# Expert ids packed six to a word, loaded once per job and decoded with register shifts on the Activation, Tensor and Vector engines

A Trainium2 kernel in raw Bass, reviewed for correctness before it was run.

## The reference

~~~python
import numpy as np
import jax
import jax.numpy as jnp
def _softmax(x, axis=-1):
    return jax.nn.softmax(x, axis=axis)
def _gelu(x):
    return jax.nn.gelu(x, approximate=True)
def _silu(x):
    return jax.nn.silu(x)
def _sigmoid(x):
    return jax.nn.sigmoid(x)
def _layernorm(x, axis=-1, eps=1e-05):
    m = jnp.mean(x, axis=axis, keepdims=True)
    v = jnp.var(x, axis=axis, keepdims=True)
    return (x - m) / jnp.sqrt(v + eps)
def _scatter_add(tgt, idx, src, axis=0):
    return tgt.at[idx].add(src)
def _segment_sum(src, seg, n):
    return jax.ops.segment_sum(src, seg, n)
kernel_name = 'mk_hybrid_d1_jaxref_r8_7ec2b7'
def setup_inputs(seed: int=0):
    np.random.seed(seed)
    _w = jnp.asarray
    def _L0_attn_a_setup():
        import jax, jax.numpy as jnp
        import numpy as np
        N_SCALES = 11
        D4 = [0.4829629131445341, 0.8365163037378079, 0.2241438680420134, -0.1294095225512604]
        B, N, D, H = (4, 256, 128, 16)
        HD = D // H
        def _shift(t, offset):
            return jnp.pad(t, ((0, 0), (0, 0), (offset, 0), (0, 0)))[:, :, :t.shape[2], :]
        key = jax.random.key(seed)
        ks = jax.random.split(key, 10)
        s = 0.02
        return {'x': jax.random.normal(ks[0], (B, N, D), jnp.float32), 'W_qkv': jax.random.normal(ks[1], (3 * D, D), jnp.float32) * s, 'b_qkv': jnp.zeros((3 * D,), jnp.float32), 'W_out': jax.random.normal(ks[2], (D, D), jnp.float32) * s, 'b_out': jnp.zeros((D,), jnp.float32), 'W_gate': jax.random.normal(ks[3], (D, D), jnp.float32) * s, 'b_gate': jnp.full((D,), 2.0, jnp.float32), 'scale_gain': jnp.zeros((N_SCALES, H), jnp.float32), 'W_qscale': jax.random.normal(ks[4], (N_SCALES, HD), jnp.float32) * 0.01, 'identity_bypass': jnp.full((H,), -4.0, jnp.float32)}
    _L0_attn_a_in = _L0_attn_a_setup()
    def _L0_attn_b_setup():
        import jax, jax.numpy as jnp
        import numpy as np
        LN_EPS = 1e-05
        key = jax.random.key(seed)
        ks = jax.random.split(key, 4)
        B_, S, D = (32, 128, 128)
        return {'x': jax.random.normal(ks[0], (B_, S, D), dtype=jnp.float32), 'A': jax.random.normal(ks[1], (D, D), dtype=jnp.float32) * 0.01, 'B': jax.random.normal(ks[2], (D, D), dtype=jnp.float32) * 0.01, 'C': jax.random.normal(ks[3], (D, D), dtype=jnp.float32) * 0.01, 'gamma': jnp.ones((D,), dtype=jnp.float32), 'beta': jnp.zeros((D,), dtype=jnp.float32)}
    _L0_attn_b_in = _L0_attn_b_setup()
    def _L0_ffn_setup():
        import jax, jax.numpy as jnp
        import numpy as np
        DIM, HIDDEN, E = (128, 512, 8)
        B, L = (2, 256)
        key = jax.random.key(seed)
        ks = jax.random.split(key, 6)
        s_in = 1.0 / np.sqrt(DIM)
        s_h = 1.0 / np.sqrt(HIDDEN)
        return {'x': jax.random.normal(ks[0], (B, L, DIM), dtype=jnp.float32), 'Wg': jax.random.uniform(ks[1], (E, DIM), jnp.float32, -s_in, s_in), 'W1': jax.random.uniform(ks[2], (E, DIM, HIDDEN), jnp.float32, -s_in, s_in), 'b1': jax.random.uniform(ks[3], (E, HIDDEN), jnp.float32, -s_in, s_in), 'W2': jax.random.uniform(ks[4], (E, HIDDEN, DIM), jnp.float32, -s_h, s_h), 'b2': jax.random.uniform(ks[5], (E, DIM), jnp.float32, -s_h, s_h)}
    _L0_ffn_in = _L0_ffn_setup()
    _d = {'L0_attn_a_x': _L0_attn_a_in['x'], 'L0_attn_a_W_qkv': _L0_attn_a_in['W_qkv'], 'L0_attn_a_b_qkv': _L0_attn_a_in['b_qkv'], 'L0_attn_a_W_out': _L0_attn_a_in['W_out'], 'L0_attn_a_b_out': _L0_attn_a_in['b_out'], 'L0_attn_a_W_gate': _L0_attn_a_in['W_gate'], 'L0_attn_a_b_gate': _L0_attn_a_in['b_gate'], 'L0_attn_a_scale_gain': _L0_attn_a_in['scale_gain'], 'L0_attn_a_W_qscale': _L0_attn_a_in['W_qscale'], 'L0_attn_a_identity_bypass': _L0_attn_a_in['identity_bypass'], 'L0_attn_b_A': _L0_attn_b_in['A'], 'L0_attn_b_B': _L0_attn_b_in['B'], 'L0_attn_b_C': _L0_attn_b_in['C'], 'L0_attn_b_gamma': _L0_attn_b_in['gamma'], 'L0_attn_b_beta': _L0_attn_b_in['beta'], 'L0_ffn_Wg': _L0_ffn_in['Wg'], 'L0_ffn_W1': _L0_ffn_in['W1'], 'L0_ffn_b1': _L0_ffn_in['b1'], 'L0_ffn_W2': _L0_ffn_in['W2'], 'L0_ffn_b2': _L0_ffn_in['b2']}
    _x0 = _d['L0_attn_a_x']
    _d['L0_attn_a_x'] = jax.random.normal(jax.random.fold_in(jax.random.key(seed), 1), (16, 512, 128), dtype=_x0.dtype)
    del _x0
    return _d
def reference(L0_attn_a_x, L0_attn_a_W_qkv, L0_attn_a_b_qkv, L0_attn_a_W_out, L0_attn_a_b_out, L0_attn_a_W_gate, L0_attn_a_b_gate, L0_attn_a_scale_gain, L0_attn_a_W_qscale, L0_attn_a_identity_bypass, L0_attn_b_A, L0_attn_b_B, L0_attn_b_C, L0_attn_b_gamma, L0_attn_b_beta, L0_ffn_Wg, L0_ffn_W1, L0_ffn_b1, L0_ffn_W2, L0_ffn_b2):
    def _L0_attn_a_ref(x, W_qkv, b_qkv, W_out, b_out, W_gate, b_gate, scale_gain, W_qscale, identity_bypass):
        import jax, jax.numpy as jnp
        import numpy as np
        N_SCALES = 11
        D4 = [0.4829629131445341, 0.8365163037378079, 0.2241438680420134, -0.1294095225512604]
        B, N, D, H = (4, 256, 128, 16)
        HD = D // H
        def _shift(t, offset):
            return jnp.pad(t, ((0, 0), (0, 0), (offset, 0), (0, 0)))[:, :, :t.shape[2], :]
        Bx, Nx, Dx = x.shape
        qkv = x @ W_qkv.T + b_qkv
        q, k, v = jnp.split(qkv, 3, axis=-1)
        q = q.reshape(Bx, Nx, H, HD).transpose(0, 2, 1, 3)
        k = k.reshape(Bx, Nx, H, HD).transpose(0, 2, 1, 3)
        v = v.reshape(Bx, Nx, H, HD).transpose(0, 2, 1, 3)
        q_offset = jnp.einsum('bhnd,sd->bhns', q, W_qscale)
        prior = scale_gain.T[None, :, None, :]
        gains = jax.nn.softmax(q_offset + prior, axis=-1)
        out = jnp.zeros_like(q)
        for j in range(N_SCALES):
            d = 1 << j
            g_j = gains[:, :, :, j:j + 1]
            for tau, h_coef in enumerate(D4):
                offset = d * tau
                if offset >= Nx:
                    continue
                k_s = k if offset == 0 else _shift(k, offset)
                v_s = v if offset == 0 else _shift(v, offset)
                qk = jnp.sum(q * k_s, axis=-1, keepdims=True)
                out = out + g_j * h_coef * qk * v_s
        bypass = jax.nn.softplus(identity_bypass)[None, :, None, None]
        local_qk = jnp.sum(q * k, axis=-1, keepdims=True)
        out = out + bypass * local_qk * v
        gathered = out.transpose(0, 2, 1, 3).reshape(Bx, Nx, Dx)
        gate = jax.nn.sigmoid(x @ W_gate.T + b_gate)
        return gathered * gate @ W_out.T + b_out
    def _L0_attn_b_ref(x, A, B, C, gamma, beta):
        import jax, jax.numpy as jnp
        import numpy as np
        LN_EPS = 1e-05
        batch, seq_len, d = x.shape
        xb = jnp.einsum('bsd,ed->sbe', x, B)
        def step(h, xb_t):
            h = jnp.tanh(h @ A.T + xb_t)
            y = h @ C.T
            return (h, y)
        h0 = jnp.zeros((batch, d), dtype=x.dtype)
        _, ys = jax.lax.scan(step, h0, xb)
        out = jnp.transpose(ys, (1, 0, 2)) + x
        mu = jnp.mean(out, axis=-1, keepdims=True)
        var = jnp.mean(jnp.square(out - mu), axis=-1, keepdims=True)
        return (out - mu) * jax.lax.rsqrt(var + LN_EPS) * gamma + beta
    def _L0_ffn_ref(x, Wg, W1, b1, W2, b2):
        import jax, jax.numpy as jnp
        import numpy as np
        DIM, HIDDEN, E = (128, 512, 8)
        B, L = (2, 256)
        gate_logits = jnp.einsum('bld,ed->ble', x, Wg)
        top1 = jnp.argmax(gate_logits, axis=-1)
        out = jnp.zeros_like(x)
        for e in range(E):
            mask = (top1 == e)[..., None]
            h = jax.nn.gelu(jnp.einsum('bld,dh->blh', x, W1[e]) + b1[e], approximate=False)
            y = jnp.einsum('blh,hd->bld', h, W2[e]) + b2[e]
            out = jnp.where(mask, y, out)
        return out
    x = L0_attn_a_x
    x = x + _L0_attn_a_ref(_layernorm(x, axis=-1), L0_attn_a_W_qkv, L0_attn_a_b_qkv, L0_attn_a_W_out, L0_attn_a_b_out, L0_attn_a_W_gate, L0_attn_a_b_gate, L0_attn_a_scale_gain, L0_attn_a_W_qscale, L0_attn_a_identity_bypass)
    x = x + _L0_ffn_ref(_layernorm(x, axis=-1), L0_ffn_Wg, L0_ffn_W1, L0_ffn_b1, L0_ffn_W2, L0_ffn_b2)
    x = x + _L0_attn_b_ref(_layernorm(x, axis=-1), L0_attn_b_A, L0_attn_b_B, L0_attn_b_C, L0_attn_b_gamma, L0_attn_b_beta)
    x = x + _L0_ffn_ref(_layernorm(x, axis=-1), L0_ffn_Wg, L0_ffn_W1, L0_ffn_b1, L0_ffn_W2, L0_ffn_b2)
    return x
_drawn_inputs = setup_inputs
def setup_inputs(seed=0):
    import zlib
    import numpy as np
    out = dict(_drawn_inputs(seed))
    spreads = {'L0_attn_a_b_qkv': (0.0, 0.443),
     'L0_attn_a_b_out': (0.0, 0.1),
     'L0_attn_a_b_gate': (2.0, 0.6),
     'L0_attn_a_scale_gain': (0.0, 0.8),
     'L0_attn_a_identity_bypass': (-4.0, 0.6),
     'L0_attn_b_gamma': (1.0, 0.2),
     'L0_attn_b_beta': (0.0, 0.1)}
    factors = {'L0_attn_a_W_qkv': 3.324,
     'L0_attn_a_W_out': 3.277,
     'L0_attn_a_W_gate': 8.0,
     'L0_attn_a_W_qscale': 8.0,
     'L0_attn_b_A': 8.0,
     'L0_attn_b_B': 4.987,
     'L0_attn_b_C': 5.377}
    for name, (base, spread) in spreads.items():
        noise = np.random.default_rng([zlib.crc32(name.encode()), seed]).standard_normal(out[name].shape)
        drawn = base * np.exp(spread * noise) if base else spread * noise
        out[name] = jnp.asarray(drawn.astype(out[name].dtype))
    for name, factor in factors.items():
        out[name] = (out[name] * factor).astype(out[name].dtype)
    return out
~~~

## The kernel before

This version passed the check below.

Parts that the change does not touch are left out, as marked.

~~~python
from collections import namedtuple
from contextlib import ExitStack
import numpy as np
import concourse.bass as bass
from concourse import mybir
F32 = mybir.dt.float32
F32R = mybir.dt.float32r
I32 = mybir.dt.int32
ACT = mybir.ActivationFunctionType
ALU = mybir.AluOpType
X_AXIS = mybir.AxisListType.X
ds = bass.ds
P = 128
NB, NT, D, H, NS, NE, NH = 16, 512, 128, 16, 11, 8, 512
HD = D // H
TILES = NB * NT // P
TT = P // NB
CT = 32
CW = CT * NB
TPC = CW // P
CHUNKS = NT // CT
GROUPS = 4
GT = TILES // GROUPS
GC = CHUNKS // GROUPS
JOBS = 2 * GROUPS
HALF = 12
ST = 2 * HALF
assert ST >= GT + NE - 1
HC = NH // P
RING = 6
EPS = 1e-5
D4 = [0.4829629131445341, 0.8365163037378079, 0.2241438680420134, -0.1294095225512604]
POW = [1 << m for m in range(9)]
TRI = [3 << m for m in range(8)]
PAD = 96 * NB
C_ID, C_UP, C_BLK, C_SEL = 0, 128, 256, 384
C_HM = C_SEL + 64
C_REV = C_HM + H
C_KT = C_REV + NE
C_SI = C_KT + GT
C_KEPT = C_SI + ST
C_ESEL = C_KEPT
C_ALL = C_ESEL + 8 * P
def constants():
    c = np.zeros((P, C_ALL), np.float32)
    k = np.arange(P)
    c[:, C_ID:C_ID + P] = np.eye(P)
    c[:, C_UP:C_UP + P] = k[:, None] < k[None, :]
    c[:, C_BLK:C_BLK + P] = k[:, None] // HD == k[None, :] // HD
    for s in range(2):
        c[:, C_SEL + 32 * s + 16 * s:C_SEL + 32 * s + 16 * s + H] = k[:, None] // HD == np.arange(H)[None, :]
    for m in range(8):
        c[:, C_ESEL + P * m:C_ESEL + P * m + P] = k[:, None] == H * m + k[None, :] // HD
    c[:, C_HM:C_HM + H] = k[:, None] // HD == np.arange(H)[None, :]
    c[:, C_REV:C_REV + NE] = NE - np.arange(NE)
    c[:, C_KT:C_KT + GT] = P * np.arange(GT)
    c[:, C_SI:C_SI + ST] = np.arange(ST)
    return c
class Steps:
    def __init__(self, eng, sem):
        self.eng, self.sem, self.base, self.n = eng, sem, 0, 0
    def enter(self, start, i, per):
        self.base, self.n = i * per + start, 0
    def leave(self, total):
        self.base, self.n = 0, total
    def done(self, ins):
        ins.then_inc(self.sem, 1)
        self.n += 1
    def wait(self):
        self.eng.wait_ge(self.sem, self.base + self.n)
def active(i):
    last = CT * (i + 1) - 1
    g0 = [m for m in range(8) if POW[m] <= last]
    g1 = [m for m in range(8) if TRI[m] <= last]
    return g0, g1, POW[8] <= last
def products_of(i):
    g0, g1, g2 = active(i)
    return 1 + len(g0) + len(g1) + int(g2)
RANGES = [(1, 2), (2, 3), (3, 4), (4, 6), (6, 8), (8, 12), (12, CHUNKS - 1)]
for _lo, _hi in RANGES:
    assert all(active(x) == active(_lo) for x in range(_lo, _hi))
PRODUCTS_BEFORE = [sum(products_of(x) for x in range(i)) for i in range(CHUNKS + 1)]
def chunk_of(slot, h):
    return None if slot.pair is None else 2 * slot.pair + h
Slot = namedtuple("Slot", "tiles prep gather pair")
SLOTS = [
    Slot(None, 0, None, None),
# ... lines 88 to 99 left out
PREP_STEPS = [14 + 4 * q for q in range(GC)]
LEAD = 3
PIECES = 5 * HALF
# ... lines 103 to 108 left out
def build(nc, a, consts, out):
    with ExitStack() as ctx:
        def sb(name, shape, dt=F32):
            return ctx.enter_context(nc.sbuf_tensor(name, shape, dt))
        def sem(name):
            return ctx.enter_context(nc.semaphore(name))
        xs = [nc.dram_tensor(f"sorted_x{f}", (ST * P, D), F32, kind="Internal").ap() for f in range(2)]
        ys = [nc.dram_tensor(f"sorted_y{f}", (ST * P, D), F32, kind="Internal").ap() for f in range(2)]
        X = sb("X", [P, TILES * D])
        XN = sb("XN", [P, TILES * D])
# ... lines 119 to 138 left out
        raw = sb("raw", [P, GT * 6])
        mean = sb("mean", [P, GT])
        rstd = sb("rstd", [P, GT])
        raw2 = sb("raw2", [P, TPC * 6])
        mean2 = sb("mean2", [P, TPC])
        rstd2 = sb("rstd2", [P, TPC])
        raw3 = sb("raw3", [P, TPC * 6])
        mean3 = sb("mean3", [P, TPC])
        rstd3 = sb("rstd3", [P, TPC])
        mom = sb("mom", [P, 5 * GT])
        slot_i = sb("slot_i", [P, JOBS * GT], I32)
        te_i = sb("te_i", [1, JOBS * ST], I32)
        xn = [sb("xn0", [P, CW])]
        xnT = sb("xnT", [P, CW])
        ah = [sb(f"ah{g}", [P, CW], F32R) for g in range(3)]
        al = [sb(f"al{g}", [P, CW], F32R) for g in range(3)]
        K = sb("K", [P, PAD + NB * NT])
        V = sb("V", [P, PAD + NB * NT])
        at = [0]
        def in_xn(n):
            at[0] += n
            assert at[0] <= TILES * D
            return XN[:, at[0] - n:at[0]]
        qT, th, acc, att = in_xn(CW), in_xn(CW), in_xn(CW), in_xn(CW)
        NPROD = 4
        prod = [in_xn(CW) for _ in range(NPROD)]
        NTERM = 4
# ... lines 166 to 199 left out
        bank = [ctx.enter_context(nc.psum_tensor(f"bank{j}", [P, 512], F32)) for j in range(8)]
        names = """consts_in weights_in w2_in norm_in filled wT_psum softplus setup_done
# ... lines 202 to 206 left out
            r_stats r_rstd r_xn r_xT_psum r_xT r_xb step_psum h_ready r_y r_stats2 r_rstd2 r_out
            f_stats f_rstd f_xn f_xT_psum f_xT f_lT_psum f_lT f_lg_psum f_lg f_onehot f_counts f_slots_ready f_scattered
            f_transposed f_turned f_hidden f_gelu f_y_psum f_y_ready f_gathered f_added out_stored""".split()
        S = {n: sem(n) for n in names}
# ... lines 211 to 213 left out
        ys_out = [sem(f"ys_out{u}") for u in range(2)]
        ident = cst[:, C_ID:C_ID + P]
        g2_first = next(i for i in range(CHUNKS) if active(i)[2])
        def sl(buf, at, width):
            return buf[:, at:at + width] if isinstance(at, int) else buf[:, ds(at, width)]
        def rows(t, at, n):
            return t[at:at + n, :] if isinstance(at, int) else t[ds(at, n), :]
        def x_dram(t, g):
            v = t.rearrange("b (g t) d -> g t b d", t=TT)
            return v[g] if isinstance(g, int) else v[ds(g, 1)].rearrange("a t b d -> (a t) b d")
        def later(i):
            return not isinstance(i, int) or i > 0
        def before(i, kind):
            return PRODUCTS_BEFORE[i] if isinstance(i, int) else (i - kind) * products_of(kind) + PRODUCTS_BEFORE[kind]
        def spread_before(i, kind):
            if isinstance(i, int):
                return PRODUCTS_BEFORE[i] - i
            return (i - kind) * (products_of(kind) - 1) + (PRODUCTS_BEFORE[kind] - kind)
        def bc_out(v):
            return v.unsqueeze(1).broadcast_to([P, TPC, D])
        block = ctx.enter_context(nc.Block())
        @block.sync
        def _(sp):
            sp.dma_start(cst[:], consts[:, 0:C_KEPT]).then_inc(S["consts_in"], 16)
            sp.dma_start(eload, consts[:, C_ESEL:C_ALL]).then_inc(S["consts_in"], 16)
            for i in range(4):
                for c in range(TPC):
                    g = i * TPC + c
                    sp.dma_start(X[:, g * D:(g + 1) * D], x_dram(a["x"], g)).then_inc(x_in[i], 16)
            with sp.Fori(1, CHUNKS // 4) as r:
                for j in range(4):
# ... lines 245 to 258 left out
            def load(n, s, u):
                if not isinstance(s, int) or n * ST + s >= RING:
                    sp.wait_ge(S["f_hidden"], s + (n * ST - (RING - 1)))
                e = sp.value_load(sl(te_i, s + n * ST, 1), min_val=0, max_val=NE - 1)
                sp.dma_start(xsb[u], rows(xs[n % 2], s * P, P)).then_inc(xs_in[u], 16)
                sp.dma_start(w1b[u], a["W1"][ds(e, 1), :, :].rearrange("a d h -> (a d) h")).then_inc(w1_in[u], 16)
            def store(n, s, u):
                sp.wait_ge(S["f_y_ready"], s + (n * ST + 1))
                sp.dma_start(rows(ys[n % 2], s * P, P), ysb[u % 2]).then_inc(ys_out[u % 2], 16)
            def tiles(n):
                sp.wait_ge(S["f_slots_ready"], 2 * n + 2)
                sp.wait_ge(S["f_scattered"], 16 * GT * (n + 1))
                for s in range(RING):
# ... lines 272 to 292 left out
        def _(pool):
# ... lines 294 to 319 left out
            MOMENTS = 4
            def head(n):
# ... lines 322 to 324 left out
                v = sl(X, n * CW, CW).rearrange("p (c d) -> p c d", d=D)
                nc.gpsimd.tensor_tensor(v, v, bc_out(brow[:, 0:D]), ALU.add).then_inc(S["xb_ready"], 1)
            def chunk(i, kind, nxt):
                n, base, adds = products_of(kind), before(i, kind), spread_before(i, kind)
# ... lines 329 to 332 left out
                for j in range(1, n):
# ... lines 334 to 336 left out
                    nc.gpsimd.tensor_tensor(acc, acc if j > 1 else term[0], term[j % NTERM],
                                            ALU.add).then_inc(S["terms_added"], 1)
            pool.wait_ge(S["norm_in"], 16 * 3)
            head(0)
# ... lines 341 to 348 left out
            def scatter(n):
                pool.wait_ge(S["f_xn"], GC * (n + 1))
                pool.wait_ge(S["f_slots_ready"], 2 * n + 1)
                if n < 2:
                    pool.wait_ge(S["zeros_written"], 16 * 2 * ((ST + 3) // 4))
# ... lines 354 to 399 left out
        def _(act):
            def load(dst, src):
                act.dma_start(dst, src).then_inc(S["weights_in"], 16)
            for j in range(3):
                load(wload[:, j * D:(j + 1) * D], a["W_qkv"][j * D:(j + 1) * D, :])
# ... lines 405 to 415 left out
            for j, n in enumerate(["b_out", "gamma", "beta"]):
                act.dma_start(brow[:, j * D:(j + 1) * D], a[n].partition_broadcast(P)).then_inc(S["norm_in"], 16)
            step = Steps(act, S["act_step"])
            act.wait_ge(S["weights_in"], 16 * 15)
            step.done(nc.scalar.activation(byp[:, 1:2], byp[:, 0:1], ACT.Abs))
            step.wait()
            step.done(nc.scalar.activation(byp[:, 2:3], byp[:, 1:2], ACT.Exp, scale=-1.0))
            step.wait()
            nc.scalar.activation(byp[:, 3:4], byp[:, 2:3], ACT.Ln, bias=1.0).then_inc(S["softplus"], 1)
            act.wait_ge(S["setup_done"], 1)
            def head(n):
                act.wait_ge(S["xT_psum"], n + 1)
                nc.scalar.activation(xnT[:], bank[0][:], ACT.Copy).then_inc(S["xT_ready"], 1)
                for j, buf in ((0, K), (1, V)):
                    act.wait_ge(S["kv_psum"], n * 2 + (j + 1))
                    nc.scalar.activation(sl(buf, n * CW + PAD, CW), bank[2 + j][:], ACT.Identity,
                                         bias=qkvb[:, 1 + j:2 + j]).then_inc(S["kv_ready"], 1)
            def queries(n, products):
                act.wait_ge(S["q_psum"], n + 1)
                if products is not None:
                    act.wait_ge(S["products_ready"], products)
                nc.scalar.activation(qT, bank[1][:], ACT.Identity, bias=qkvb[:, 0:1]).then_inc(S["q_ready"], 1)
            by_scale = gains.rearrange("p (c h s) -> p c s h", c=TPC, h=H)
            def weights(n):
                act.wait_ge(S["shifted"], n + 1)
                nc.scalar.activation(gains, gains, ACT.Exp).then_inc(S["exp"], 1)
                act.wait_ge(S["gains_ready"], n + 1)
                nc.scalar.activation(w01[0][:].rearrange("p (c m h) -> p c m h", c=TPC, h=H), by_scale[:, :, 0:8, :],
                                     ACT.Copy, scale=D4[1]).then_inc(S["scaled"], 1)
                nc.scalar.activation(w8[:].rearrange("p (c h) -> p c h", c=TPC), by_scale[:, :, 8, :],
                                     ACT.Copy, scale=D4[1]).then_inc(S["scaled"], 1)
                nc.scalar.activation(w01[1][:].rearrange("p (c m h) -> p c m h", c=TPC, h=H), by_scale[:, :, 0:8, :],
                                     ACT.Copy, scale=D4[3]).then_inc(S["scaled"], 1)
                act.wait_ge(S["rows_psum"], n + 1)
                nc.scalar.activation(wt[0][:], bank[2][:], ACT.Copy).then_inc(S["rows_ready"], 1)
                nc.scalar.activation(wt[1], bank[3][:], ACT.Copy).then_inc(S["rows_ready"], 1)
                nc.scalar.activation(wt[2][0:H, :], bank[0][0:H, :], ACT.Copy).then_inc(S["rows_ready"], 1)
            def chunk(i, kind, nxt):
                n, base = products_of(kind), before(i, kind)
                act.wait_ge(S["gate_psum"], i + 1)
                if later(i):
                    act.wait_ge(S["gated"], i)
                nc.scalar.activation(th, bank[1][:], ACT.Tanh, scale=0.5, bias=halfgb[:]).then_inc(S["gate_ready"], 1)
                if nxt is not None:
                    head(nxt)
                act.wait_ge(S["a0_ready"], i + 1)
                nc.scalar.activation(ah[0][:], af[0][:], ACT.Copy).then_inc(S["a0_high"], 1)
                if nxt is not None:
                    queries(nxt, base + n)
                act.wait_ge(S["a1_ready"], i + 1)
                nc.scalar.activation(ah[1][:], af[1][:], ACT.Copy).then_inc(S["a1_high"], 1)
                if kind >= g2_first:
                    act.wait_ge(S["a2_ready"], i + (1 - g2_first))
                    nc.scalar.activation(ah[2][0:H, :], af[0][0:H, :], ACT.Copy).then_inc(S["a2_high"], 1)
                if nxt is not None:
# ... lines 471 to 475 left out
            for lo, hi in RANGES:
                with act.Fori(lo, hi) as i:
                    chunk(i, lo, i + 1)
            chunk(CHUNKS - 1, CHUNKS - 1, None)
            def tokens_out(n, q):
                m = n * GC + q
                act.wait_ge(S["f_xT_psum"], m + 1)
                act.wait_ge(S["f_lT_psum"], m)
                nc.scalar.activation(xnT[:], bank[1][:], ACT.Copy).then_inc(S["f_xT"], 1)
            def logits_out(n):
                act.wait_ge(S["f_lT_psum"], (n + 1) * GC)
                act.wait_ge(S["f_lg_psum"], n)
                nc.scalar.activation(lT, bank[4][:], ACT.Copy).then_inc(S["f_lT"], 1)
            def turned(n, s):
                u = s % 2
                act.wait_ge(S["f_transposed"], n * ST + s + 1)
                if n * ST + s >= 2:
                    act.wait_ge(S["f_hidden"], n * ST + s - 1)
                nc.scalar.activation(xTb[u], bank[0][:, 0:P], ACT.Copy).then_inc(S["f_turned"], 1)
            def gelu(n, s, half):
                u = s % 2
                e = act.value_load(te_i[:, n * ST + s:n * ST + s + 1], min_val=0, max_val=NE - 1)
                act.wait_ge(S["f_hidden"], n * ST + s + 1)
                if n * ST + s >= 2:
                    act.wait_ge(S["f_y_psum"], n * ST + s - 1)
                for c in (2 * half, 2 * half + 1):
                    last = nc.scalar.activation(hT[u][:, c * P:(c + 1) * P], bank[2 + u][:, c * P:(c + 1) * P],
                                                ACT.Gelu, bias=b1T[:, ds(e * HC + c, 1)])
                if half:
                    last.then_inc(S["f_gelu"], 1)
            def state(c, k):
                act.wait_ge(S["step_psum"], c * CT + k + 1)
                nc.scalar.activation(hid[c % 2][:, k * NB:(k + 1) * NB], bank[6 + c % 2][:, k * NB:(k + 1) * NB],
                                     ACT.Tanh).then_inc(S["h_ready"], 1)
            for slot in SLOTS:
                for h in range(2):
                    c = chunk_of(slot, h)
                    for k in range(CT):
                        if c is not None:
                            state(c, k)
                        if slot.tiles is not None:
                            if h == 0 and k == LEAD:
                                act.wait_ge(S["f_slots_ready"], 2 * slot.tiles + 2)
                                turned(slot.tiles, 0)
                            for s, part in pieces_after(h, k):
                                if part == 1 and s + 1 < ST:
                                    turned(slot.tiles, s + 1)
                                if part >= 3:
                                    gelu(slot.tiles, s, part - 3)
                        if slot.prep is not None and h == 0:
                            if k in PREP_STEPS:
                                tokens_out(slot.prep, PREP_STEPS.index(k))
                            if k == CT - 2:
                                logits_out(slot.prep)
        @block.tensor
        def _(pe):
            pe.wait_ge(S["consts_in"], 32)
            pe.wait_ge(S["weights_in"], 16 * 15)
            for j in range(8):
                nc.tensor.transpose(bank[j // 4][:, (j % 4) * P:(j % 4 + 1) * P], wload[:, j * D:(j + 1) * D], ident)
            nc.tensor.transpose(bank[2][:, 0:NE], small[0:NE, 0:D], ident[0:NE, 0:NE])
# ... lines 537 to 646 left out
            def prep_logits(n, q):
                pe.wait_ge(S["f_xT"], n * GC + q + 1)
                if q == 0:
                    pe.wait_ge(S["f_slots_ready"], 2 * n)
                nc.tensor.matmul(bank[4][32 * q:32 * q + 32, :], wgT[:], xnT[:], start=True,
                                 stop=True).then_inc(S["f_lT_psum"], 1)
# ... lines 653 to 657 left out
            def counts(n):
                w = GT * NE
                pe.wait_ge(S["f_onehot"], n + 1)
                nc.tensor.matmul(bank[4][:, 0:w], cst[:, C_UP:C_UP + P], oh, start=True, stop=True)
                nc.tensor.matmul(bank[4][:, w:2 * w], ones[:], oh, start=True, stop=True).then_inc(S["f_counts"], 1)
            def turn(n, s):
                pe.wait_ge(xs_in[s % RING], 16 * (n * (ST // RING) + s // RING + 1))
                pe.wait_ge(S["f_turned"], n * ST + s)
                nc.tensor.transpose(bank[0][:, 0:P], xsb[s % RING], ident).then_inc(S["f_transposed"], 1)
            def hidden(n, s, half):
                u = s % 2
                if half == 0:
                    pe.wait_ge(S["f_turned"], n * ST + s + 1)
                    pe.wait_ge(w1_in[s % RING], 16 * (n * (ST // RING) + s // RING + 1))
                    if n * ST + s >= 2:
                        pe.wait_ge(S["f_gelu"], n * ST + s - 1)
                for c in (2 * half, 2 * half + 1):
                    last = nc.tensor.matmul(bank[2 + u][:, c * P:(c + 1) * P], w1b[s % RING][:, c * P:(c + 1) * P],
                                            xTb[u], start=True, stop=True)
                if half:
                    last.then_inc(S["f_hidden"], 1)
            def result(n, s, half):
                u = s % 2
                e = pe.value_load(te_i[:, n * ST + s:n * ST + s + 1], min_val=0, max_val=NE - 1)
                if half == 0:
                    pe.wait_ge(S["f_gelu"], n * ST + s + 1)
                    pe.wait_ge(S["f_y_ready"], n * ST + s)
                for c in (2 * half, 2 * half + 1):
                    last = nc.tensor.matmul(bank[5][:, 0:D], hT[u][:, c * P:(c + 1) * P],
                                            w2[:, ds(e * (HC * D) + c * D, D)], start=(c == 0), stop=(c == HC - 1),
                                            skip_group_check=True)
                if half:
                    last.then_inc(S["f_y_psum"], 1)
            def piece(n, s, part):
                if part == 0 and s + 1 < ST:
                    turn(n, s + 1)
                if part in (1, 2):
                    hidden(n, s, part - 1)
                if part in (3, 4) and s > 0:
                    result(n, s - 1, part - 3)
            def recurrence_columns(c):
                pe.wait_ge(S["r_xn"], c + 1)
                if c > 1:
                    pe.wait_ge(S["r_stats2"], c - 1)
                columns(bank[1], c * CW).then_inc(S["r_xT_psum"], 1)
            def recurrence_inputs(c):
                pe.wait_ge(S["r_xT"], c + 1)
                nc.tensor.matmul(bank[6 + c % 2][:], abcT[:, D:2 * D], xrT, start=True, stop=True,
                                 skip_group_check=True).then_inc(S["r_xb"], 1)
            def recurrence_output(c):
                u = c % 2
                for k in range(TPC):
# ... lines 710 to 722 left out
            for slot in SLOTS:
# ... lines 724 to 726 left out
                for h in range(2):
                    c = chunk_of(slot, h)
                    for k in range(CT):
                        if c is not None:
                            recurrence_step(c, k)
                            if k == 2 and c > 0:
                                if h == 1 and slot.prep is not None:
                                    pe.wait_ge(S["f_lg"], slot.prep + 1)
                                recurrence_output(c - 1)
                            if k == 10 and c + 1 < CHUNKS:
                                recurrence_columns(c + 1)
                            if k == 20 and c + 1 < CHUNKS:
                                recurrence_inputs(c + 1)
                        if slot.tiles is not None:
                            if h == 0 and k == LEAD:
                                pe.wait_ge(S["f_slots_ready"], 2 * slot.tiles + 2)
                                turn(slot.tiles, 0)
                            for s, part in pieces_after(h, k):
                                piece(slot.tiles, s, part)
                        if slot.prep is not None and h == 0:
                            if k == PREP_STEPS[0] and c is not None:
                                pe.wait_ge(S["r_xT"], c + 2)
                            if k == PREP_STEPS[0] and slot.prep == JOBS - 1:
                                pe.wait_ge(S["r_stats2"], CHUNKS)
                            if k in PREP_STEPS:
                                prep_columns(slot.prep, PREP_STEPS.index(k))
                            if k - 2 in PREP_STEPS:
                                prep_logits(slot.prep, PREP_STEPS.index(k - 2))
                            if k == CT - 1:
                                logit_rows(slot.prep)
                        if slot.prep is not None and h == 1 and k == 4:
                            counts(slot.prep)
                if slot.tiles is not None:
                    for half in range(2):
                        result(slot.tiles, ST - 1, half)
                if slot.pair == CHUNKS // 2 - 1:
                    pe.wait_ge(S["h_ready"], CHUNKS * CT + 1)
                    recurrence_output(CHUNKS - 1)
        @block.vector
        def _(dve):
            V_ = nc.vector
            step = Steps(dve, S["dve_step"])
            V_.memset(zero[:], 0.0)
            V_.memset(ones[:], 1.0).then_inc(S["filled"], 1)
            V_.memset(K[:, 0:PAD], 0.0)
            V_.memset(V[:, 0:PAD], 0.0)
            step.done(V_.memset(wgT[:], 0.0))
# ... lines 774 to 778 left out
            dve.wait_ge(S["weights_in"], 16 * 15)
            V_.tensor_scalar(halfgb[:], qkvb[:, 3:4], 0.5, None, ALU.mult)
            dve.wait_ge(S["softplus"], 1)
            step.done(V_.scalar_tensor_tensor(out=byp[:, 4:5], in0=byp[:, 0:1], scalar=0.0, in1=byp[:, 3:4],
                                              op0=ALU.max, op1=ALU.add))
            step.wait()
            step.done(V_.tensor_scalar(byp[:, 5:6], byp[:, 4:5], D4[0], None, ALU.add))
            step.wait()
            V_.tensor_scalar(blkw[:], cst[:, C_BLK:C_BLK + P], byp[:, 5:6], None, ALU.mult)
            dve.wait_ge(S["wT_psum"], 1)
            V_.tensor_copy(projT[:], bank[0][:])
# ... lines 790 to 829 left out
            def softmax(n):
# ... lines 831 to 836 left out
                V_.tensor_tensor(g3, g3, gmax.unsqueeze(2).broadcast_to([P, TPC * H, NS]),
                                 ALU.mult).then_inc(S["gains_ready"], 1)
            def shift_weights(n):
                by_scale = gains.rearrange("p (c h s) -> p c s h", c=TPC, h=H)
# ... lines 841 to 846 left out
                V_.scalar_tensor_tensor(out=w8v, in0=by_scale[:, :, 7, :], scalar=D4[2], in1=w8v,
                                        op0=ALU.mult, op1=ALU.add).then_inc(S["weights_ready"], 1)
            def gate(n, adds):
                dve.wait_ge(S["gate_ready"], n + 1)
                dve.wait_ge(S["terms_added"], adds)
                V_.scalar_tensor_tensor(out=att, in0=th, scalar=1.0, in1=acc, op0=ALU.add,
                                        op1=ALU.mult).then_inc(S["gated"], 1)
            def residual(n):
                dve.wait_ge(S["y_psum"], n + 1)
                dve.wait_ge(S["xb_ready"], n + 1)
                V_.tensor_tensor(sl(X, n * CW, CW), sl(X, n * CW, CW), bank[0][:], ALU.add).then_inc(S["resid"], 1)
            STEPS = 4
            def chunk(i, kind, nxt, loaded):
# ... lines 860 to 864 left out
                def product(j):
# ... lines 866 to 869 left out
                    V_.tensor_tensor(prod[j % NPROD], qT, sl(K, i * CW + (PAD - NB * shifts[j]), CW),
                                     ALU.mult).then_inc(S["products_ready"], 1)
                def pack(g, bk, used, h=P):
                    dve.wait_ge(S["products_used"], used)
                    V_.tensor_tensor(af[g % 2][0:h, :], bank[bk][0:h, :], wt[g][0:h, :], ALU.mult).then_inc(
                        S[f"a{g}_ready"], 1)
                def low(g, h=P):
# ... lines 877 to 879 left out
                def make_term(j):
# ... lines 881 to 888 left out
                    V_.tensor_tensor(term[j % NTERM], bank[6 + j % 2][:], sl(V, i * CW + (PAD - NB * shifts[j]), CW),
                                     ALU.mult).then_inc(S["terms_ready"], 1)
                dve.wait_ge(S["q_ready"], i + 1)
                dve.wait_ge(S["kv_ready"], i * 2 + 2)
# ... lines 893 to 981 left out
            def assign(n):
# ... lines 983 to 990 left out
                tmp3 = tmp.rearrange("p (e k) -> p e k", e=NE)
                kt = cst[:, C_KT:C_KT + GT].unsqueeze(1).broadcast_to([P, NE, GT])
                step.done(V_.tensor_tensor(tmp3, inc3[:, :, GT - 1:GT].broadcast_to([P, NE, GT]), kt, ALU.is_gt))
                step.wait()
                step.done(V_.tensor_reduce(ntl, tmp3, X_AXIS, ALU.add))
                step.wait()
                step.done(V_.tensor_tensor_scan(ctl, ones[:, 0:NE], ntl, 0.0, ALU.mult, ALU.add))
                step.wait()
                step.done(V_.tensor_tensor(bas, ctl, ntl, ALU.subtract))
                step.done(V_.tensor_tensor(v3(tmp), incl.rearrange("p (e g) -> p g e", e=NE), tot, ALU.subtract))
                step.wait()
                step.done(V_.tensor_tensor(v3(tmp), v3(tmp), below, ALU.add))
                step.wait()
                step.done(V_.scalar_tensor_tensor(out=v3(tmp), in0=bas.unsqueeze(1).broadcast_to(full), scalar=float(P),
                                                  in1=v3(tmp), op0=ALU.mult, op1=ALU.add))
                step.wait()
                step.done(V_.tensor_tensor(tmp, tmp, oh, ALU.mult))
                step.wait()
                step.done(V_.tensor_reduce(slotf, v3(tmp), X_AXIS, ALU.add))
                step.wait()
                V_.tensor_copy(slot_i[:, n * GT:(n + 1) * GT], slotf).then_inc(S["f_slots_ready"], 1)
                t3v, dims = t3[0:1, :].rearrange("p (s e) -> p s e", e=NE - 1), [1, ST, NE - 1]
                step.done(V_.tensor_tensor(t3v, cst[0:1, C_SI:C_SI + ST].unsqueeze(2).broadcast_to(dims),
                                           ctl[0:1, 0:NE - 1].unsqueeze(1).broadcast_to(dims), ALU.is_ge))
                step.wait()
                step.done(V_.tensor_reduce(tef[0:1, :], t3v, X_AXIS, ALU.add))
                step.wait()
                V_.tensor_copy(te_i[:, n * ST:(n + 1) * ST], tef[0:1, :]).then_inc(S["f_slots_ready"], 1)
            def result(n, s):
                u, t = s % 2, n * ST + s
                e = dve.value_load(te_i[:, t:t + 1], min_val=0, max_val=NE - 1)
                dve.wait_ge(S["f_y_psum"], t + 1)
                if t >= 2:
                    dve.wait_ge(ys_out[u], 16 * (t // 2))
                V_.tensor_tensor(ysb[u], bank[5][:, 0:D], b2bc[:, ds(e * D, D)],
                                 ALU.add).then_inc(S["f_y_ready"], 1)
            def add_results(n):
                dve.wait_ge(S["f_gathered"], 16 * GT * (n + 1))
                at, w = n % GROUPS * GT * D, GT * D
                V_.tensor_tensor(X[:, at:at + w], X[:, at:at + w], XN[:, at:at + w], ALU.add).then_inc(S["f_added"], 1)
                dve.wait_ge(S["f_added"], n + 1)
            def in_stats(c):
                at = c * CW
# ... lines 1034 to 1042 left out
            def out_stats(c):
                dve.wait_ge(S["r_y"], c + 1)
                dve.wait_ge(S["r_xn"], c + 1)
                if c:
                    dve.wait_ge(S["r_out"], c)
                step.done(V_.tensor_tensor(res, XN[:, c * CW:(c + 1) * CW], bank[1][:], ALU.add))
                step.wait()
                statistics(lambda k: res[:, k * D:(k + 1) * D], lambda k: raw2[:, 6 * k:6 * k + 6], S["r_stats2"])
            def out_residual(c):
                dve.wait_ge(S["r_rstd2"], c + 1)
                for k in range(TPC):
                    last = V_.tensor_scalar(res[:, k * D:(k + 1) * D], res[:, k * D:(k + 1) * D],
                                            mean2[:, k:k + 1], rstd2[:, k:k + 1], ALU.subtract, ALU.mult)
                step.done(last)
                step.wait()
                r3 = res.rearrange("p (c d) -> p c d", d=D)
                step.done(V_.tensor_tensor(r3, r3, bc_out(brow[:, D:2 * D]), ALU.mult))
                step.wait()
                step.done(V_.tensor_tensor(r3, r3, bc_out(brow[:, 2 * D:3 * D]), ALU.add))
                step.wait()
                at = c * CW
                V_.tensor_tensor(X[:, at:at + CW], X[:, at:at + CW], res, ALU.add).then_inc(S["r_out"], 1)
            dve.wait_ge(S["w2_in"], 32)
            V_.memset(hid[1][:, CW - NB:CW], 0.0).then_inc(S["h_ready"], 1)
            for slot in SLOTS:
                if slot.pair == 0:
                    add_results(0)
                    in_stats(0)
                    in_normalise(0)
                    in_columns(0)
                for h in range(2):
                    c, n = chunk_of(slot, h), slot.prep if h == 0 else None
                    tiles = iter(range(11) if h == 0 else range(11, ST)) if slot.tiles is not None else iter(())
                    def results(count):
                        for _ in range(count):
                            s = next(tiles, None)
                            if s is not None:
                                result(slot.tiles, s)
                    if slot.tiles is not None and h == 0:
                        dve.wait_ge(S["f_slots_ready"], 2 * slot.tiles + 2)
                    if h == 1 and slot.prep is not None:
                        choose(slot.prep)
                    if c is not None and c > 0:
                        out_stats(c - 1)
                    if c is not None and c + 1 < CHUNKS:
                        in_stats(c + 1)
                    if slot.prep == JOBS - 1 and h == 0:
                        out_stats(CHUNKS - 1)
                        out_residual(CHUNKS - 1)
                        dve.wait_ge(S["r_out"], CHUNKS)
                    results(1)
                    if c is not None and c > 0:
                        out_residual(c - 1)
                        dve.wait_ge(S["r_out"], c)
                    if c is not None and c + 1 < CHUNKS:
                        in_normalise(c + 1)
                    results(1)
                    if h == 1 and slot.prep is not None:
                        assign(slot.prep)
                    for q in range(GC):
                        if n is not None:
                            prep_stats(n, q)
                        if q == 1:
                            results(1)
                    if c is not None and c + 1 < CHUNKS:
                        in_columns(c + 1)
                    for q in range(GC):
# ... lines 1110 to 1116 left out
_ARGS = {
# ... lines 1118 to 1124 left out
def kernel(**inputs):
# ... lines 1126 to 1129 left out
    for short, name in _ARGS.items():
        arr = np.ascontiguousarray(inputs[name])
        arrays[f"in_{short}"] = arr
        args[short] = nc.dram_tensor(f"in_{short}", arr.shape, mybir.dt.from_np(arr.dtype), kind="ExternalInput").ap()
    arrays["in_consts"] = constants()
    consts = nc.dram_tensor("in_consts", (P, C_ALL), F32, kind="ExternalInput").ap()
    out = nc.dram_tensor("out_x", (NB, NT, D), F32, kind="ExternalOutput").ap()
# ... lines 1137 to 1140 left out
~~~

## The change

Three engines fetched the expert id of each sorted tile from SBUF with their own `value_load`, up to twice per tile. The new version has the Vector engine pack six three-bit ids into one int32 word at the end of `assign`, so that a job of 24 tiles needs four words in `te_p`. Each engine loads those four words once per job and takes an id out with a shift and a mask. The sync engine keeps reading `te_i`, because its loads index by a loop variable.

~~~diff
--- before.py
+++ after.py
@@ -24,9 +24,10 @@
 GC = CHUNKS // GROUPS
 JOBS = 2 * GROUPS
 HALF = 12
 ST = 2 * HALF
-assert ST >= GT + NE - 1
+PACK = 6
+assert NE == 8 and ST % PACK == 0 and ST >= GT + NE - 1
 HC = NH // P
 RING = 6
 EPS = 1e-5
 D4 = [0.4829629131445341, 0.8365163037378079, 0.2241438680420134, -0.1294095225512604]
@@ -37,9 +38,10 @@
 C_HM = C_SEL + 64
 C_REV = C_HM + H
 C_KT = C_REV + NE
 C_SI = C_KT + GT
-C_KEPT = C_SI + ST
+C_PW = C_SI + ST
+C_KEPT = C_PW + ST
 C_ESEL = C_KEPT
 C_ALL = C_ESEL + 8 * P
 def constants():
     c = np.zeros((P, C_ALL), np.float32)
@@ -54,8 +56,9 @@
     c[:, C_HM:C_HM + H] = k[:, None] // HD == np.arange(H)[None, :]
     c[:, C_REV:C_REV + NE] = NE - np.arange(NE)
     c[:, C_KT:C_KT + GT] = P * np.arange(GT)
     c[:, C_SI:C_SI + ST] = np.arange(ST)
+    c[:, C_PW:C_PW + ST] = NE ** (np.arange(ST) % PACK)
     return c
 class Steps:
     def __init__(self, eng, sem):
         self.eng, self.sem, self.base, self.n = eng, sem, 0, 0
@@ -147,8 +150,9 @@
         rstd3 = sb("rstd3", [P, TPC])
         mom = sb("mom", [P, 5 * GT])
         slot_i = sb("slot_i", [P, JOBS * GT], I32)
         te_i = sb("te_i", [1, JOBS * ST], I32)
+        te_p = sb("te_p", [1, JOBS * ST // PACK], I32)
         xn = [sb("xn0", [P, CW])]
         xnT = sb("xnT", [P, CW])
         ah = [sb(f"ah{g}", [P, CW], F32R) for g in range(3)]
         al = [sb(f"al{g}", [P, CW], F32R) for g in range(3)]
@@ -228,8 +232,13 @@
         def spread_before(i, kind):
             if isinstance(i, int):
                 return PRODUCTS_BEFORE[i] - i
             return (i - kind) * (products_of(kind) - 1) + (PRODUCTS_BEFORE[kind] - kind)
+        def packed_experts(eng, n):
+            w = ST // PACK
+            return [eng.value_load(te_p[:, n * w + k:n * w + k + 1], min_val=0, max_val=NE ** PACK - 1) for k in range(w)]
+        def expert(words, s):
+            return (words[s // PACK] >> (3 * (s % PACK))) & (NE - 1)
         def bc_out(v):
             return v.unsqueeze(1).broadcast_to([P, TPC, D])
         block = ctx.enter_context(nc.Block())
         @block.sync
@@ -491,11 +500,11 @@
                 act.wait_ge(S["f_transposed"], n * ST + s + 1)
                 if n * ST + s >= 2:
                     act.wait_ge(S["f_hidden"], n * ST + s - 1)
                 nc.scalar.activation(xTb[u], bank[0][:, 0:P], ACT.Copy).then_inc(S["f_turned"], 1)
-            def gelu(n, s, half):
+            def gelu(n, s, half, words):
                 u = s % 2
-                e = act.value_load(te_i[:, n * ST + s:n * ST + s + 1], min_val=0, max_val=NE - 1)
+                e = expert(words, s)
                 act.wait_ge(S["f_hidden"], n * ST + s + 1)
                 if n * ST + s >= 2:
                     act.wait_ge(S["f_y_psum"], n * ST + s - 1)
                 for c in (2 * half, 2 * half + 1):
@@ -515,14 +524,15 @@
                             state(c, k)
                         if slot.tiles is not None:
                             if h == 0 and k == LEAD:
                                 act.wait_ge(S["f_slots_ready"], 2 * slot.tiles + 2)
+                                words = packed_experts(act, slot.tiles)
                                 turned(slot.tiles, 0)
                             for s, part in pieces_after(h, k):
                                 if part == 1 and s + 1 < ST:
                                     turned(slot.tiles, s + 1)
                                 if part >= 3:
-                                    gelu(slot.tiles, s, part - 3)
+                                    gelu(slot.tiles, s, part - 3, words)
                         if slot.prep is not None and h == 0:
                             if k in PREP_STEPS:
                                 tokens_out(slot.prep, PREP_STEPS.index(k))
                             if k == CT - 2:
@@ -675,11 +685,11 @@
                     last = nc.tensor.matmul(bank[2 + u][:, c * P:(c + 1) * P], w1b[s % RING][:, c * P:(c + 1) * P],
                                             xTb[u], start=True, stop=True)
                 if half:
                     last.then_inc(S["f_hidden"], 1)
-            def result(n, s, half):
+            def result(n, s, half, words):
                 u = s % 2
-                e = pe.value_load(te_i[:, n * ST + s:n * ST + s + 1], min_val=0, max_val=NE - 1)
+                e = expert(words, s)
                 if half == 0:
                     pe.wait_ge(S["f_gelu"], n * ST + s + 1)
                     pe.wait_ge(S["f_y_ready"], n * ST + s)
                 for c in (2 * half, 2 * half + 1):
@@ -687,15 +697,15 @@
                                             w2[:, ds(e * (HC * D) + c * D, D)], start=(c == 0), stop=(c == HC - 1),
                                             skip_group_check=True)
                 if half:
                     last.then_inc(S["f_y_psum"], 1)
-            def piece(n, s, part):
+            def piece(n, s, part, words):
                 if part == 0 and s + 1 < ST:
                     turn(n, s + 1)
                 if part in (1, 2):
                     hidden(n, s, part - 1)
                 if part in (3, 4) and s > 0:
-                    result(n, s - 1, part - 3)
+                    result(n, s - 1, part - 3, words)
             def recurrence_columns(c):
                 pe.wait_ge(S["r_xn"], c + 1)
                 if c > 1:
                     pe.wait_ge(S["r_stats2"], c - 1)
@@ -739,11 +749,12 @@
                                 recurrence_inputs(c + 1)
                         if slot.tiles is not None:
                             if h == 0 and k == LEAD:
                                 pe.wait_ge(S["f_slots_ready"], 2 * slot.tiles + 2)
+                                words = packed_experts(pe, slot.tiles)
                                 turn(slot.tiles, 0)
                             for s, part in pieces_after(h, k):
-                                piece(slot.tiles, s, part)
+                                piece(slot.tiles, s, part, words)
                         if slot.prep is not None and h == 0:
                             if k == PREP_STEPS[0] and c is not None:
                                 pe.wait_ge(S["r_xT"], c + 2)
                             if k == PREP_STEPS[0] and slot.prep == JOBS - 1:
@@ -757,9 +768,9 @@
                         if slot.prep is not None and h == 1 and k == 4:
                             counts(slot.prep)
                 if slot.tiles is not None:
                     for half in range(2):
-                        result(slot.tiles, ST - 1, half)
+                        result(slot.tiles, ST - 1, half, words)
                 if slot.pair == CHUNKS // 2 - 1:
                     pe.wait_ge(S["h_ready"], CHUNKS * CT + 1)
                     recurrence_output(CHUNKS - 1)
         @block.vector
@@ -1014,12 +1025,19 @@
                                            ctl[0:1, 0:NE - 1].unsqueeze(1).broadcast_to(dims), ALU.is_ge))
                 step.wait()
                 step.done(V_.tensor_reduce(tef[0:1, :], t3v, X_AXIS, ALU.add))
                 step.wait()
-                V_.tensor_copy(te_i[:, n * ST:(n + 1) * ST], tef[0:1, :]).then_inc(S["f_slots_ready"], 1)
-            def result(n, s):
+                V_.tensor_copy(te_i[:, n * ST:(n + 1) * ST], tef[0:1, :])
+                step.done(V_.tensor_tensor(t3[0:1, 0:ST], tef[0:1, :], cst[0:1, C_PW:C_PW + ST], ALU.mult))
+                step.wait()
+                step.done(V_.tensor_reduce(tef[0:1, 0:ST // PACK], t3[0:1, 0:ST].rearrange("p (w k) -> p w k", k=PACK),
+                                           X_AXIS, ALU.add))
+                step.wait()
+                V_.tensor_copy(te_p[:, n * (ST // PACK):(n + 1) * (ST // PACK)], tef[0:1, 0:ST // PACK]).then_inc(
+                    S["f_slots_ready"], 1)
+            def result(n, s, words):
                 u, t = s % 2, n * ST + s
-                e = dve.value_load(te_i[:, t:t + 1], min_val=0, max_val=NE - 1)
+                e = expert(words, s)
                 dve.wait_ge(S["f_y_psum"], t + 1)
                 if t >= 2:
                     dve.wait_ge(ys_out[u], 16 * (t // 2))
                 V_.tensor_tensor(ysb[u], bank[5][:, 0:D], b2bc[:, ds(e * D, D)],
@@ -1076,11 +1094,12 @@
                     def results(count):
                         for _ in range(count):
                             s = next(tiles, None)
                             if s is not None:
-                                result(slot.tiles, s)
+                                result(slot.tiles, s, words)
                     if slot.tiles is not None and h == 0:
                         dve.wait_ge(S["f_slots_ready"], 2 * slot.tiles + 2)
+                        words = packed_experts(dve, slot.tiles)
                     if h == 1 and slot.prep is not None:
                         choose(slot.prep)
                     if c is not None and c > 0:
                         out_stats(c - 1)
~~~

## The check

The check is the build for the chip, then a run in the instruction-level simulator with its race detector on. The run must end, and the outputs must be finite and agree with the reference within bounds. The ways it can end:

A. it passes
B. a data race: two accesses to the same memory (SBUF, PSUM or DRAM) that nothing orders, a PSUM bank conflict among them
C. a semaphore race: a wait that different increments can meet, or an increment or clear that is not ordered with a wait and can change what the wait sees
D. deadlock or hang: instructions wait on each other for ever, whether the build finds the cycle, the simulator stops, or the run times out
E. NaN or inf turns up in an output or on the way
F. wrong values: finite, but they differ from the reference by more than the check allows
G. a read of memory that was never written or still holds another tile's data, or an access out of bounds
H. the build refuses the kernel: no space, an operand or instruction that the hardware rules do not allow, or a check of the builder such as low-precision accumulation
I. the chip stops the program with an error

## The review, before the run

**`te_i`, now without its own increment.** The Vector engine writes it, and the sync engine reads it in `load` after `sp.wait_ge(S["f_slots_ready"], 2 * n + 2)`. The second increment of the job has moved to the copy into `te_p`, three Vector instructions later. Two `step.wait()` calls lie between, each on an instruction issued after the `te_i` copy. The passing version already relies on in-order Vector completion: `out_residual` gives only the last of four `tensor_scalar` calls to `step.done(last)` and then reads all of `res`. Ordered.

**`f_slots_ready` counts.** There are still two increments per job, one from the `slot_i` copy and one from the `te_p` copy. `scatter` waits for 2n+1, the tile consumers for 2n+2, and `prep_logits` for 2n. Nothing shifts.

**`te_p`.** It has 8·24/6 = 32 columns, and job n writes columns 4n to 4n+3 only, so no word is rewritten. The Activation and Tensor engines call `packed_experts` directly after `wait_ge(S["f_slots_ready"], 2 * slot.tiles + 2)` at `k == LEAD`. The Vector engine does so after its own wait at h == 0. No read comes early, and no new wait can close a cycle.

**Scratch `t3` and `tef`.**
- The first reduction into `tef` is followed by `step.wait()`, so the `te_i` copy and the multiply both read finished data, and `t3` is free to overwrite.
- The multiply writes `t3[0:1, 0:ST]`, inside the 168 columns already used, and is waited for before the reduction.
- That reduction overwrites `tef[0:1, 0:4]`. Its earlier readers are the `te_i` copy and the multiply, both earlier in the queue and covered by the wait.
- The final copy waits on the reduction. `Steps` counts in Python, and the two added steps per job enter both increments and waits.

**Shapes.** The multiply is [1,24] by [1,24]. The reduction is [1,4,6] to [1,4], and the copy is [1,4] to [1,4]. All start at partition 0.

**Numerics.** `tef` counts seven comparisons, so it lies in 0 to 7. The weights are 1, 8, …, 32768. The largest word is 7·(8^6−1)/7 = 262143, below 2^24, so the fp32 products and sum are exact in any order. The int32 copy is exact and matches `max_val=NE ** PACK - 1`. The Vector engine page of the Trainium skill gives 2^24 as the limit for exact integers.

**Decoding.** Tile s uses word s//6 and shift 3·(s%6), from 0 to 15, matching `C_PW`. For s = 23 that is word 3, shift 15. With ids at most 7, the `w2` slice ends at 7·512 + 384 + 128 = 4096, and `b1T` is indexed at most at 31.

**Constants.** `C_PW` starts at 512 and `C_KEPT` becomes 536. `C_ESEL` follows `C_KEPT`, and both constant loads use the symbolic bounds. The kept block grows by 96 bytes per partition and `te_p` adds 128. The visible buffers do not suggest a limit that close, but the full allocation is not shown.

**Python scoping.** `words` is assigned in each engine's function and rebound at h == 0, and it stays valid through h == 1 and the trailing `result(slot.tiles, ST - 1, half, words)`. On the Vector engine the closure `results` reads it at call time, and its iterator is empty when `slot.tiles` is `None`. `turn` and `turned` for tile 0 start at `LEAD`, so pieces cannot sensibly come earlier.

**Registers.** Four words stay live through a slot. The old code made many more loads, but with short lives. The Tensor, Activation and Vector loops over `SLOTS` are Python-unrolled, so no branch can make a cached value stale.

**Least trusted place.** `(words[s // PACK] >> (3 * (s % PACK))) & (NE - 1)` depends on the builder lowering shift and mask on runtime values, and deriving a bound of 7 for the slices. If it cannot lower them, the build stops. No line shown uses these operators elsewhere, though the form is ordinary integer register arithmetic.

Chances: A 83%, B 3%, C 1%, D 2%, E 1%, F 2%, G 1%, H 6%, I 1%.

Forecast: A.

## The result

The version passed the check.

## Why

The version passed: the build accepted it, the simulated run ended, the race detector was quiet and the outputs agreed with the reference. The reasons below come from the code, since no run with a part left out is shown.

**The moved increment.** The copy into `te_i` lost its `.then_inc(S["f_slots_ready"], 1)`, and the copy into `te_p` now carries it. The sync engine still reads `te_i` after `sp.wait_ge(S["f_slots_ready"], 2 * n + 2)`. The carrier is three Vector instructions later in the same queue, and two `step.wait()` calls on later instructions stand between. So the count reaches 2n+2 only after both tables are written. Had the increment stayed on the `te_i` copy, an engine could have loaded `te_p` before it was written. Had both copies carried one, each job would add three: a wait for 2n+2 could pass before `te_p` is written from the first job on, and a wait for 2n+1 could pass early from the second (not run).

**Scratch used twice.** `tef` holds 24 ids and then four words. The `te_i` copy and the multiply both read the ids. The reduction that overwrites columns 0 to 3 comes after the `step.wait()` on the multiply. Another wait stands between that reduction and the final copy. Without the first wait, the reduction could read unfinished products in `t3` (not run). The same `step` count feeds increments and waits, so two added steps per job cannot unbalance it.

**Exact packing.** The weights are `NE ** (np.arange(ST) % PACK)`, so 1 to 32768. The largest word is 8^6 − 1 = 262143, far below 2^24. Every product and partial sum is an exact fp32 integer. `PACK` = 12 also divides 24, but would need 36 bits and would break both fp32 and int32 (not run).

**Decoding.** Weight 8^(s % 6) matches the shift `3 * (s % PACK)`, and `& (NE - 1)` removes the ids above. Tile 23 takes word 3 with shift 15. An id of 7 ends the `w2` slice at 4096 and indexes `b1T` at 31 at most.

**Loads against stores.** All three engines call `packed_experts` directly after waiting for `2 * slot.tiles + 2`. `te_p` has 8·24/6 = 32 columns, and each job owns four, so no word is rewritten while in use.

**Constants.** `C_PW` lies before `C_KEPT`, so the load `consts[:, 0:C_KEPT]` brings it in. The Vector engine already reads other columns of the same load before this use, at `C_BLK` in the setup and at `C_SI` in `assign`. `C_ESEL` is defined from `C_KEPT` and moves with it.

The build settles that shift and mask on a loaded value are accepted here, and the matching values make wrong decoding unlikely. The evidence does not show how the builder lowers them, how many registers stay free, which experts the drawn inputs reached, or whether any time was saved.

## On a chip

The `te_i` table now reaches the sync engine under a later instruction's increment, so a chip run rests on Vector writes landing in queue order; the code leans on the same order elsewhere, and no chip run is shown. The Trainium skill's Vector engine page measures stale same-engine reads where no semaphore stands between writer and reader, and here `step.wait()` stands before each dependent read in the packing chain.

## The review in hindsight

The forecast was right. Two steps decided it: following the single increment from the `te_i` copy to the `te_p` copy while keeping two per job, and working out 262143 against 2^24.

It placed its doubt on `(words[s // PACK] >> (3 * (s % PACK))) & (NE - 1)`, which was fair, because no other printed line uses those operators on a loaded value; the printed code could not settle it.

One support was weaker than it looked. For `te_i` it cited `out_residual`, where the Vector engine reads its own earlier writes, while `te_i` is read by another engine. A closer precedent is `gelu`, where only the last of the activations carries `last.then_inc(S["f_gelu"], 1)` and the Tensor engine then reads all of `hT[u]`. That is the Activation engine, but it has the same form: one late increment covering earlier writes for a reader on another engine. The conclusion is unchanged.

## What to carry to other kernels

When an increment moves from one write to a later one, list every reader of the first buffer and check that the later instruction follows that write in the same compute engine's queue (DMAs issued from one queue need not complete in order), then recount the increments per trip against every wait. When small integers are packed through fp32 arithmetic, work out the largest word and compare it with 2^24, and check that weights, shifts and mask use the same stride. When scratch is reused for the packing, find the wait that ends its last read before the overwrite.
